# A change to a kernel

A Trainium2 kernel in raw Bass. Each change is traced through the code before it is run; then its result is given, and at the end why.

## The inputs

From the reference program:

~~~python
kernel_name = 'mk_adaln_d1_jaxref_r4_683526'
_drawn_inputs = setup_inputs
def setup_inputs(seed: int=0):
    np.random.seed(seed)
    _w = jnp.asarray
    def _L0_attn_setup():
        import jax, jax.numpy as jnp
        import numpy as np
        import math
        B, T, E = (1, 512, 256)
        H = 16
        D = E // H
        L = 64
        key = jax.random.key(seed)
        ks = jax.random.split(key, 7)
        s = lambda fan: 1.0 / math.sqrt(fan)
        return {'hidden_states': jax.random.normal(ks[0], (B, T, E), dtype=jnp.float32), 'Wq': jax.random.normal(ks[1], (E, E), dtype=jnp.float32) * s(E), 'Wk_down': jax.random.normal(ks[2], (L, E), dtype=jnp.float32) * s(E), 'Wv_down': jax.random.normal(ks[3], (L, E), dtype=jnp.float32) * s(E), 'q_to_latent': jax.random.normal(ks[4], (H, D, L), dtype=jnp.float32) * s(D), 'v_up': jax.random.normal(ks[5], (H, L, D), dtype=jnp.float32) * s(L), 'Wout': jax.random.normal(ks[6], (E, E), dtype=jnp.float32) * s(E)}
    _L0_attn_in = _L0_attn_setup()
    def _L0_ffn_setup():
        import jax, jax.numpy as jnp
        import numpy as np
        import math
        E = 16
        TOP_K = 2
        D = 256
        F = 1024
        SH = 512
        key = jax.random.key(seed)
        ks = jax.random.split(key, 10)
        s = lambda k, shape, fan: jax.random.normal(k, shape, jnp.float32) / np.sqrt(fan)
        return {'x': jax.random.normal(ks[0], (32, 64, D), jnp.float32), 'gate_w': s(ks[1], (E, D), D), 'up_w': s(ks[2], (E, F, D), D), 'up_b': s(ks[3], (E, F), D), 'gw': s(ks[4], (E, F, D), D), 'gb': s(ks[5], (E, F), D), 'down_w': s(ks[6], (E, D, F), F), 'down_b': s(ks[7], (E, D), F), 'sh_gate_w': s(ks[8], (SH, D), D), 'sh_up_w': s(ks[9], (SH, D), D), 'sh_down_w': s(jax.random.fold_in(key, 11), (D, SH), SH)}
    _L0_ffn_in = _L0_ffn_setup()
    _L0_c = _w((lambda *s: np.random.randn(*s).astype(np.float32) * 0.05)(8, 256))
    _L0_wmod = _w((lambda *s: np.random.randn(*s).astype(np.float32) * 0.05)(256, 6 * 256) * 256 ** (-0.5))
    _d = {'L0_attn_hidden_states': _L0_attn_in['hidden_states'], 'L0_attn_Wq': _L0_attn_in['Wq'], 'L0_attn_Wk_down': _L0_attn_in['Wk_down'], 'L0_attn_Wv_down': _L0_attn_in['Wv_down'], 'L0_attn_q_to_latent': _L0_attn_in['q_to_latent'], 'L0_attn_v_up': _L0_attn_in['v_up'], 'L0_attn_Wout': _L0_attn_in['Wout'], 'L0_ffn_gate_w': _L0_ffn_in['gate_w'], 'L0_ffn_up_w': _L0_ffn_in['up_w'], 'L0_ffn_up_b': _L0_ffn_in['up_b'], 'L0_ffn_gw': _L0_ffn_in['gw'], 'L0_ffn_gb': _L0_ffn_in['gb'], 'L0_ffn_down_w': _L0_ffn_in['down_w'], 'L0_ffn_down_b': _L0_ffn_in['down_b'], 'L0_ffn_sh_gate_w': _L0_ffn_in['sh_gate_w'], 'L0_ffn_sh_up_w': _L0_ffn_in['sh_up_w'], 'L0_ffn_sh_down_w': _L0_ffn_in['sh_down_w'], 'L0_c': _L0_c, 'L0_wmod': _L0_wmod}
    _x0 = _d['L0_attn_hidden_states']
    _d['L0_attn_hidden_states'] = jax.random.normal(jax.random.fold_in(jax.random.key(seed), 1), (8, 512, 256), dtype=_x0.dtype)
    del _x0
    return _d
def setup_inputs(seed=0):
    import zlib
    import numpy as np
    out = dict(_drawn_inputs(seed))
    spreads = {}
    factors = {'L0_ffn_up_b': 5.241, 'L0_ffn_gb': 5.091, 'L0_ffn_down_b': 6.25}
    for name, (base, spread) in spreads.items():
        noise = np.random.default_rng([zlib.crc32(name.encode()), seed]).standard_normal(out[name].shape)
        drawn = base * np.exp(spread * noise) if base else spread * noise
        out[name] = jnp.asarray(drawn.astype(out[name].dtype))
    for name, factor in factors.items():
        out[name] = (out[name] * factor).astype(out[name].dtype)
    return out
~~~

## The kernel

This version passes the check below. Parts that the changes do not touch are left out, as marked.

~~~python
from contextlib import ExitStack
import concourse.bass as bass
from concourse import mybir
ALU = mybir.AluOpType
ACT = mybir.ActivationFunctionType
F32 = mybir.dt.float32
F32R = mybir.dt.float32r
BF16 = mybir.dt.bfloat16
I32 = mybir.dt.int32
U32 = mybir.dt.uint32
NB = 8
T = 512
D = 256
NH = 16
DH = 16
NU = 16
NE = 16
# ... lines 18 to 22 left out
ROW = D + NE + D
SPAN = {0: (0, 512), 1: (512, 384), 3: (896, 128), 2: (1024, 256)}
MSPAN = {3: (0, 512), 2: (512, 384), 0: (896, 128), 1: (1024, 256)}
class Lane:
    def __init__(self, sem):
        self.sem, self.n, self.ops, self.seen = sem, 0, [], {}
    def wait(self, *marks):
        for m in marks:
            if m is None:
                continue
            sem, v = m
            if self.seen.get(sem.name, 0) < v:
                self.seen[sem.name] = v
                self.ops.append((None, sem, v))
    def do(self, f):
        self.n += 1
        self.ops.append((f, self.sem, 1))
        return (self.sem, self.n)
    def quiet(self, f):
        self.ops.append((f, None, 0))
    def dma(self, c, f):
        c.n += 16
        self.ops.append((f, c.sem, 16))
        return (c.sem, c.n)
    def last(self):
        return (self.sem, self.n)
# ... lines 49 to 59 left out
def block_program(nc, x, wq, wkd, wvd, q2l, vup, wo, gate, uw, ub, gw, gb, dw, db, sg, su, sd, ct, wmod,
                  cst, cpos, out):
    ctx = ExitStack()
    with ctx:
        def sem(name):
            return ctx.enter_context(nc.semaphore(name))
        def sb_in(stack, name, shape, dt=F32):
            return stack.enter_context(nc.sbuf_tensor(name, shape, dt))
        def dram(name, shape, dt=F32):
            return nc.dram_tensor(name, shape, dt).ap()
        PE, DVE, AC, PL, SP = (Lane(sem(n)) for n in ("s_pe", "s_dve", "s_act", "s_pool", "s_sp"))
        def count(name):
            return Count(sem(name))
        LB = ctx.enter_context(nc.psum_tensor("LB", [128, 1536], F32))
        MB = ctx.enter_context(nc.psum_tensor("MB", [128, 1536], F32))
        UB = ctx.enter_context(nc.psum_tensor("UB", [128, 512], F32))
        XB = ctx.enter_context(nc.psum_tensor("XB", [128, 512], F32))
        modD = dram("modD", [NB, 6, D])
        sdD = dram("sdD", [NU, 2, 128, 2, 512])
        udD = dram("udD", [NU, 2, 128, 512])
        rdD = dram("rdD", [NU, 8, 512])
        hD = dram("hD", [NB, 128, 2, 2, 512])
        xD = dram("xD", [NB, 128, 4, D])
        tab = dram("tab", [NB * T, ROW])
        tabv = tab.rearrange("(b k p) r -> b p k r", k=4, p=128)
        outv = out.rearrange("b (k p) d -> b p k d", p=128)
        out2 = out.rearrange("b t d -> (b t) d")
        xv = x.rearrange("b (k p) d -> b p k d", p=128)
        C = sb_in(ctx, "C", [128, 512])
        ident, Gm, Lm, iotaf = C[:, 0:128], C[:, 128:256], C[:, 256:384], C[:, 384:512]
        LG = sb_in(ctx, "LG", [128, 512])
        ubT = sb_in(ctx, "ubT", [128, NE, 8])
        gbT = sb_in(ctx, "gbT", [128, NE, 8])
# ... lines 93 to 118 stand in the diff
        grr = sb_in(pro, "grr", [128, 96])
        modS = sb_in(pro, "modS", [NB, 6 * D])
        modA = sb_in(pro, "modA", [NB, 2, D])
        modB = sb_in(pro, "modB", [NB, 2, D])
        WM = sb_in(pro, "WM", [128, 2, 3 * 512])
# ... lines 124 to 148 stand in the diff
        c_nm = [count(f"c_nm{i}") for i in range(2)]
        c_u = [count(f"c_u{i}") for i in range(2)]
        c_ur = [count(f"c_ur{i}") for i in range(2)]
        c_bt = [count(f"c_bt{i}") for i in range(2)]
        c_gt = count("c_gt")
        c_d8 = [count(f"c_d8{i}") for i in range(2)]
        c_rd = [count(f"c_rd{i}") for i in range(2)]
        c_h2, c_hd, c_xd = count("c_h2"), count("c_hd"), count("c_xd")
        raw = {"wq": wqr[:], "wo": wor[:]}
        kd, vd, q2, vu = (kdr[:, i, :] for i in range(4))
# ... lines 159 to 190 stand in the diff
        m = DVE.do(lambda e: e.tensor_scalar(sT, sT, 1.0, None, ALU.add))
        DVE.wait(m)
        m = DVE.do(lambda e: e.reciprocal(sT, sT))
# ... lines 194 to 259 stand in the diff
                f = (lambda e, i=i, c=c, a=a, b=b: e.matmul(ps, a(c), b(c), start=(i == 0), stop=(i == 5)))
                if i < 5:
                    PE.quiet(f)
                else:
                    m = PE.do(f)
            return m
        def stats(b, blocks, stt, mvt):
            for k in blocks:
                m = DVE.do(lambda e, k=k: e.bn_stats(stt[:, k, :], X[:, b % 4, k, :]))
            return m
        def moments(stt, mvt, rst, nmt, after, free):
            DVE.wait(after, free)
            for k in range(4):
                m = DVE.do(lambda e, k=k: e.bn_aggr(mvt[:, k, :], stt[:, k, :]))
# ... lines 274 to 280 stand in the diff
        def stats1(b):
            DVE.wait(m_xl[b], s.get("rs1"))
            s["s1", b] = stats(b, range(4), st, mv)
        def moments1(b):
            s["m1", b] = s["rs1"] = moments(st, mv, rs, nm1, s["s1", b], s.get(("xh", b - 1)))
        def scale1(b, half):
            AC.wait(s["m1", b], s.get(("hTp", b - 1)), m_xl[b])
            for k in (2 * half, 2 * half + 1):
# ... lines 289 to 325 stand in the diff
                for r, part in enumerate((0, 1, 0) if kind == 0 else (0, 0, 1)):
# ... lines 327 to 345 stand in the diff
            base = 64 * (u % 2)
            PE.wait(s["stack", u, k // 4])
            for bank, blocks in ((0, (3,)), (1, (2, 0)), (2, (1,))):
                PE.wait(mfree[bank])
                for i in blocks:
                    o, w = MSPAN[i]
                    m = PE.do(lambda e, i=i, o=o, w=w: e.matmul(MB[:, o:o + w], QS[base:base + 48, k, i * 128:(i + 1) * 128],
                                                               KS[base:base + 48, k, 0:w], start=True, stop=True))
                DVE.wait(m, s.get(("nmT", u - 1, k // 4)))
                for i in blocks:
                    o, w = MSPAN[i]
                    DVE.wait(s.get(("junk", i)))
                    mfree[bank] = s["junk", i] = DVE.do(lambda e, i=i, o=o, w=w: e.tensor_tensor_reduce(
                        junk[:, o:o + w], MB[:, o:o + w], MK[:, 512 - w:512], 1.0, -3e38, ALU.add, ALU.max,
                        NM[:, k // 4, 4 * (k % 4) + i:4 * (k % 4) + i + 1]))
            s["nm", u, k] = mfree[2]
            if k % 4 == 3:
# ... lines 363 to 374 stand in the diff
                m = SP.dma(c_nm[half], lambda e, r=r, src=src: e.dma_start(
                    QS[base + r:base + r + 1, 4 * half:4 * half + 4, :].rearrange("p h (i t) -> p (h i) t", t=128).bitcast(F32),
                    src[half][:].bitcast(F32)))
            s["nmd", u, half] = m
        def main(u, k):
            base = 64 * (u % 2)
            n = (8 * u + k)
            slot = n % NP
            PE.wait(s["stack", u, k // 4], s["nmd", u, k // 4])
            for bank, blocks in ((0, (0,)), (1, (1, 3)), (2, (2,))):
                PE.wait(lfree[bank])
                for j in blocks:
                    o, w = SPAN[j]
                    m = PE.do(lambda e, j=j, o=o, w=w: e.matmul(LB[:, o:o + w], KS[base:base + 50, k, j * 128:(j + 1) * 128],
# ... lines 389 to 391 left out
            s["main", u, k] = m
            AC.wait(m0, s.get(("pvn", n - NP)))
            lfree[0] = m1 = AC.do(lambda e: e.activation(P[slot][:, 0:512], LB[:, 0:512], ACT.Exp))
            AC.wait(m)
            m2 = AC.do(lambda e: e.activation(P[slot][:, 512:1280], LB[:, 512:1280], ACT.Exp))
            lfree[1] = lfree[2] = m2
            PL.wait(m2)
            d1 = P[slot][:, 0:1024].rearrange("p (a t) -> p a t", a=2)[:, :, 0:128]
            d2 = P[slot][:, 896:1152].rearrange("p (a t) -> p a t", a=2)
            for dd in (d1, d2):
                m = PL.do(lambda e, dd=dd: e.affine_select(out=dd, in_=dd, compare_op=ALU.is_ge, fill=0.0, base=0,
                                                          pattern=[[0, 2], [1, 128]], channel_multiplier=-1))
            s["P", n] = m
        def pv(u, g):
            b, c = u // 2, u % 2
            PE.wait(s["V", b, 0], s["V", b, 1], ufree[0])
            for h in range(4):
                PE.wait(s["P", 8 * u + 4 * g + h])
            for j in range(4):
                o, w = SPAN[j]
                for h in range(4):
                    slot = (8 * u + 4 * g + h) % NP
                    hd = 8 * c + 4 * g + h
                    m = PE.do(lambda e, j=j, o=o, w=w, h=h, slot=slot, hd=hd: e.matmul(
                        UB[32 * h:32 * h + 32, 128 * j:512], V[b % 2][:, j, hd, :], P[slot][:, o:o + w],
# ... lines 417 to 419 left out
            s["pv", u, g] = m
            AC.wait(m, s.get(("uw", u - 1, g)))
            m = ufree[0] = AC.do(lambda e: e.activation(Us[g][:], UB[:], ACT.Copy))
            SP.wait(m)
            s["uw", u, g] = SP.dma(c_u[g], lambda e: e.dma_start(udD[u, g], Us[g][:]))
        def denominators(u):
            SP.wait(s["uw", u, 0], s["uw", u, 1], s.get(("rdw", u - 2)))
            for g in range(2):
                src = udD[u, g].rearrange("(h r) (c t) -> h r c t", r=32, t=32)[:, DH, :, :]
                m = SP.dma(c_d8[u % 2], lambda e, g=g, src=src: e.dma_start(D8[u % 2][64 * g:64 * g + 64, :], src))
            s["d8", u] = m
        def inverses(u):
            DVE.wait(s["d8", u])
            m = DVE.do(lambda e: e.reciprocal(D8[u % 2][:], D8[u % 2][:]))
            SP.wait(m)
            s["rdw", u] = SP.dma(c_rd[u % 2], lambda e: e.dma_start(rdD[u].rearrange("h (c t) -> (h c) t", t=32), D8[u % 2][:]))
        def gather_heads(u):
            SP.wait(s["rdw", u], s.get(("norm", u - 2)))
            for g in range(2):
                src = udD[u, g].rearrange("(h r) t -> h r t", r=32)
                SP.dma(c_ur[u % 2], lambda e, g=g, src=src: e.dma_start(HT[u % 2][64 * g:64 * g + 64, :], src[:, 0:DH, :]))
            s["ur", u] = SP.dma(c_ur[u % 2], lambda e: e.dma_start(
                DN[u % 2][:], rdD[u].unsqueeze(1).broadcast_to([8, DH, 512])))
        def normalise(u):
            b, c = u // 2, u % 2
            PL.wait(s["ur", u], s.get(("hn", u - 1)))
            s["norm", u] = PL.do(lambda e: e.tensor_tensor(nf[:], HT[u % 2][:], DN[u % 2][:], ALU.mult))
        def split_heads(u):
            b, c = u // 2, u % 2
            m = s["norm", u]
            AC.wait(m, s.get(("out", b - 1, 1)))
# ... lines 451 to 466 stand in the diff
            m = s["x2p"] = s["x2", b, i] = PL.do(lambda e: e.tensor_tensor(xs, xs, tf[:], ALU.add))
        def stats2(b, i):
            DVE.wait(s["x2", b, i], s.get("rs2"))
            s["s2", b] = stats(b, (2 * i, 2 * i + 1), st2, mv2)
            if i == 1:
                SP.wait(s["x2", b, 0], s["x2", b, 1])
                s["xd", b] = SP.dma(c_xd, lambda e: e.dma_start(xD[b], X[:, b % 4, :, :]))
        def moments2(b):
            s["rs2"] = moments(st2, mv2, rs2, nm2, s["s2", b], s.get("th"))
        def scale2(b, half):
            AC.wait(s["rs2"], s.get(("h2", b - 1)))
            for k in (2 * half, 2 * half + 1):
                m = AC.do(lambda e, k=k: e.activation(th[:, k, :], X[:, b % 4, k, :], ACT.Identity, bias=nm2[:, k:k + 1],
                                                      scale=rs2[:, k:k + 1]))
            s["th"] = s["th", b, half] = m
        def shift2(b, half):
            ks = slice(2 * half, 2 * half + 2)
            PL.wait(s["th", b, half], s.get(("h2T", b - 1, 1)), s.get(("tabw", b - 1)), m_bt[b])
            m = PL.do(lambda e: e.tensor_tensor(th[:, ks, :], th[:, ks, :], BT[b % 2][:, 1:2, :].broadcast_to([128, 2, D]), ALU.mult))
            PL.wait(m)
            m = PL.do(lambda e: e.tensor_tensor(H2[:, ks, :], th[:, ks, :], BT[b % 2][:, 2:3, :].broadcast_to([128, 2, D]), ALU.add))
            s["h2", b] = m
            if half == 1:
                SP.wait(m)
# ... lines 491 to 546 stand in the diff
                    scale2(b - 2, 1)
                    if b + 2 < NB:
                        SP.wait(s["th", b - 2, 1])
                        load_x(b + 2, s["xd", b - 2])
                if old2 and k in (0, 2):
                    shift2(b - 2, k // 2)
            else:
# ... lines 554 to 562 stand in the diff
                    scores(b - 2)
                if old and k == 6:
                    moments2(b - 1)
                if old and k == 7:
# ... lines 567 to 572 stand in the diff
                if u + 1 < NU:
                    maxima(u + 1, k)
                if k == 4 and u < NU:
# ... lines 576 to 590 stand in the diff
            return sb_in(ctx, name, shape, dt)
        WG = [[sb(f"WG{i}{p}", [128, 2, F], F32R) for p in "hl"] for i in range(2)]
        WU = [[sb(f"WU{i}{p}", [128, 2, F], F32R) for p in "hl"] for i in range(2)]
        WD = [sb(f"WD{p}", [128, 8, D], F32R) for p in "hl"]
        WR = [sb(f"WR{i}", [128, 2048]) for i in range(2)]
        SIL = [sb(f"SIL{i}", [128, 512]) for i in range(2)]
        HF = [sb(f"HF{i}", [128, 512]) for i in range(2)]
        HTh, HTl = sb("HTh", [128, 8, 512], F32R), sb("HTl", [128, 8, 512], F32R)
        XT = [sb(f"XT{i}", [128, 2, 2, 512], F32R) for i in range(2)]
        EO = sb("EO", [128, 4, D])
        tb = [sb(f"tb{i}", [128, D]) for i in range(2)]
        DB = [sb(f"DB{i}", [128, D]) for i in range(2)]
# ... lines 603 to 608 left out
        XL = sb_in(B, "XL", [128, 4, D])
        GBt = [sb_in(B, f"GBt{i}", [128, D]) for i in range(2)]
        S = sb_in(B, "S", [128, 512])
# ... lines 612 to 619 left out
        XG = [sb(f"XG{i}", [128, 4, ROW]) for i in range(2)]
        c_wr = [count(f"c_wr{i}") for i in range(2)]
        c_xt = [count(f"c_xt{i}") for i in range(2)]
        c_xl, c_st, c_out, c_cp = count("c_xl"), count("c_st"), count("c_out"), count("c_cp")
        c_gb = [count(f"c_gb{i}") for i in range(2)]
        c_db = [count(f"c_db{i}") for i in range(2)]
        c_xg = [count(f"c_xg{i}") for i in range(2)]
        c_sc = count("c_sc")
        for lane in (PE, DVE, AC, PL, SP):
# ... lines 629 to 633 left out
        def piece(dst, src, k, n):
# ... lines 635 to 637 left out
            m = SP.dma(c_wr[i], lambda e: e.dma_start(WR[i][:, 0:k * n].rearrange("p (k n) -> p k n", k=k), src))
# ... lines 639 to 647 left out
            def cut(j):
                ks, cs = cuts[j]
                def f(free=None):
                    AC.wait(m, free)
                    mh = AC.do(lambda e: e.activation(dst[0][:, ks, cs], rv[:, ks, cs], ACT.Copy))
                    DVE.wait(m, mh, free)
                    ml = DVE.do(lambda e: e.tensor_tensor(dst[1][:, ks, cs], rv[:, ks, cs], dst[0][:, ks, cs].bitcast(F32),
                                                          ALU.subtract))
# ... lines 656 to 663 left out
        def glu(m, i, wg, wu, xt, ready, bg, bu, slot, hfree, mid):
            ps = (LB, MB)[i]
            PE.wait(ready, setfree[i][0])
            cs = slice(128 * m, 128 * m + 128)
            mg = terms3(ps[:, 0:512], lambda k: wg[0][:, k, cs], lambda k: wg[1][:, k, cs],
# ... lines 669 to 671 left out
            mu = terms3(ps[:, 512:1024], lambda k: wu[0][:, k, cs], lambda k: wu[1][:, k, cs],
                        lambda k: xt[:, 0, k, :], lambda k: xt[:, 1, k, :])
            AC.wait(mg, s.get(("hf", i)))
            ms = setfree[i][0] = AC.do(lambda e: e.activation(SIL[i][:], ps[:, 0:512], ACT.Silu, bias=bg))
            flush()
            DVE.wait(mu, ms, s.get(("ht", i)))
            mf = setfree[i][1] = s["hf", i] = DVE.do(lambda e: e.scalar_tensor_tensor(
                out=HF[i][:], in0=ps[:, 512:1024], scalar=bu, in1=SIL[i][:], op0=ALU.add, op1=ALU.mult))
            def split():
                AC.wait(mf, hfree)
                mh = AC.do(lambda e: e.activation(HTh[:, slot, :], HF[i][:], ACT.Copy))
                PL.wait(mf, mh, hfree)
# ... lines 684 to 687 left out
        def down(q, slots, last):
            ps = (LB, MB)[q % 2][:, 1024:1280]
# ... lines 690 to 707 left out
        def score_v():
            AC.wait(*ends)
# ... lines 710 to 721 left out
        def spread_v():
            DVE.wait(c["ST"])
            m = c["PT"] = DVE.do(lambda e: e.tensor_copy(PT[:], UB[:]))
            SP.wait(m)
            for k in range(4):
                dst = tab.rearrange("(b k p) r -> k p b r", k=4, p=128)[k, :, :, D:D + NE]
# ... lines 728 to 731 left out
        def bit(n):
            def v():
                if n < 29:
                    DVE.wait(c["mm"])
# ... lines 736 to 764 left out
        def tie_v():
            DVE.wait(c["mm"])
# ... lines 767 to 779 left out
        def pos_v():
# ... lines 781 to 783 left out
            DVE.wait(c["mm"])
# ... lines 785 to 793 left out
        def val_v():
            mt = c["tk"]
            DVE.wait(c["mm"])
# ... lines 797 to 816 left out
        def index(e_):
# ... lines 818 to 833 left out
            PL.wait(m, c["stored"], s.get(("eo", e_ - 2)))
# ... lines 835 to 839 left out
        def turn(e_, ck):
# ... lines 841 to 843 left out
            AC.wait(m, s.get(("glu", e_ - 2)))
            m1 = AC.do(lambda e: e.activation(XT[e_ % 2][:, 0, ck, :], XB[:], ACT.Copy))
            DVE.wait(m, m1)
# ... lines 847 to 850 left out
        for dst, src, k, n in (([w[:, :, 0:SH] for w in WG[1]], sg, 2, SH), ([w[:, :, 0:SH] for w in WU[1]], su, 2, SH),
                               ([w[:, 0:4, :] for w in WD], sd, 4, D)):
# ... lines 853 to 871 left out
        for b in range(NB):
# ... lines 873 to 895 left out
            for q in range(4):
                ps, m = down(q, [4 * (b % 2) + j for j in range(4)], None)
# ... lines 898 to 916 left out
        PL.wait(c["V4"], c["stored"], s["outb", NB - 1])
# ... lines 918 to 930 left out
        for e_ in range(NE):
# ... lines 932 to 958 left out
            PL.wait(scat[0])
            for q in range(4):
                ps, m = down(q, list(range(8)), None)
# ... lines 962 to 970 left out
                PL.wait(m)
# ... lines 972 to 982 left out
        PL.wait(scat[0])
# ... lines 984 to 999 left out
def constants():
    import numpy as np
    p = np.arange(128)
    cst = np.zeros((128, 512), np.float32)
# ... lines 1004 to 1013 left out
def kernel(**inputs):
# ... lines 1015 to 1021 left out
    cst, cpos = constants()
# ... lines 1023 to 1054 left out
~~~

## The check

Each version is built for the chip and then run in the instruction-level simulator with its race detector on. The run must end, and the outputs must be finite and agree with the reference within bounds. A version can fail by a data race, a semaphore race, a deadlock, NaN or inf, wrong values, a read of memory that it has not written, or a refusal by the build. The simulator fills memory that was never written with NaN and refuses most reads of bytes that still belong to an earlier tile. The race detector takes semaphore waits and drains, with what follows from them, as order. Queue order serves between TensorE's matmuls and transposes, except in the row-tile case below; on another engine it does not order a compute instruction's write after an earlier compute instruction's read, whatever the distance. It also counts as data races, when nothing orders them, two engines on one PSUM bank and 32-partition quadrant, reads included; two matmuls from different row tiles of one tiling mode into one bank and quadrant; and two Pool instructions in which different Q7 cores both read or both write the same 16 partitions, the cores being counted from each operand's start partition. A wait on an engine's compute instruction covers its earlier compute instructions. Most reads of SBUF or PSUM bytes last written under another tensor's name are refused, padding included.

## Change 1, to the kernel above

~~~diff
--- before.py
+++ after.py
@@ -93,26 +93,46 @@
         A = ExitStack()
         def sa(name, shape, dt=F32):
             return sb_in(A, name, shape, dt)
+        W = {"wo": (sa("woh", [128, 2, 256], F32R), sa("wol", [128, 2, 256], F32R))}
+        GPh, GPl = sa("GPh", [128, 2, 240], F32R), sa("GPl", [128, 2, 240], F32R)
+        X = sa("X", [128, 4, 4, D])
+        HT = [sa(f"HT{i}", [128, 512]) for i in range(2)]
+        DN = [sa(f"DN{i}", [128, 512]) for i in range(2)]
+        D8 = [sa(f"D8{i}", [128, 32]) for i in range(2)]
+        nf = sa("nf", [128, 512])
+        HNh = sa("HNh", [128, 2, 512], F32R)
+        HNl = sa("HNl", [128, 2, 512], F32R)
+        BT = [sa(f"BT{i}", [128, 3, D]) for i in range(2)]
+        tf = sa("tf", [128, 2, D])
+        th = sa("th", [128, 4, D])
+        H2 = sa("H2", [128, 4, D])
+        h2 = sa("h2", [128, 2, 2, 512], F32R)
+        halfc = sa("halfc", [128, 4])
+        st2 = sa("st2", [128, 4, 6])
+        mv2 = sa("mv2", [128, 4, 2])
+        rs2 = sa("rs2", [128, 4])
+        nm2 = sa("nm2", [128, 4])
+        for n in ("wq", "wk", "wv"):
+            W[n] = (sa(n + "h", [128, 2, 256], F32R), sa(n + "l", [128, 2, 256], F32R))
         MK = sa("MK", [128, 512])
-        W = {n: (sa(n + "h", [128, 2, 256], F32R), sa(n + "l", [128, 2, 256], F32R)) for n in ("wq", "wk", "wv", "wo")}
-        GPh, GPl = sa("GPh", [128, 2, 240], F32R), sa("GPl", [128, 2, 240], F32R)
         modT = sa("modT", [128, 2, 2, NB])
         QS = sa("QS", [128, 8, 512], F32R)
         KS = sa("KS", [128, 8, 512], F32R)
-        X = sa("X", [128, 4, 4, D])
         xh = sa("xh", [128, 4, D])
         st = sa("st", [128, 4, 6])
         mv = sa("mv", [128, 4, 2])
         rs = sa("rs", [128, 4])
-        halfc = sa("halfc", [128, 4])
         nm1 = sa("nm1", [128, 4])
-        nm2 = sa("nm2", [128, 4])
-        D8 = [sa(f"D8{i}", [128, 32]) for i in range(2)]
         hf = sa("hf", [128, 2, 512])
         hh = sa("hh", [128, 2, 512], F32R)
         hl = sa("hl", [128, 2, 512], F32R)
         ST = [sa(f"ST{i}", [128, 2, 512], F32R) for i in range(4)]
         V = [sa(f"V{i}", [128, 4, NH, 32]) for i in range(2)]
+        NM = sa("NM", [128, 2, 16])
+        NMh = [sa(f"NMh{i}", [16, 128], F32R) for i in range(2)]
+        NMl = [sa(f"NMl{i}", [16, 128], F32R) for i in range(2)]
+        junk = sa("junk", [128, 1280], BF16)
+        Us = [sa(f"Us{i}", [128, 512]) for i in range(2)]
         pro = ExitStack()
         wqr, wor = sb_in(pro, "wqr", [128, 512]), sb_in(pro, "wor", [128, 512])
         kdr = sb_in(pro, "kdr", [64, 4, 256])
@@ -124,25 +144,8 @@
         pro.close()
         NP = 6
         P = [sa(f"P{i}", [128, 1280]) for i in range(NP)]
-        NM = sa("NM", [128, 2, 16])
-        NMh = [sa(f"NMh{i}", [16, 128], F32R) for i in range(2)]
-        NMl = [sa(f"NMl{i}", [16, 128], F32R) for i in range(2)]
-        junk = sa("junk", [128, 1280], BF16)
-        Us = [sa(f"Us{i}", [128, 512]) for i in range(2)]
-        HT = [sa(f"HT{i}", [128, 512]) for i in range(2)]
-        DN = [sa(f"DN{i}", [128, 512]) for i in range(2)]
-        nf = sa("nf", [128, 512])
-        HNh = sa("HNh", [128, 2, 512], F32R)
-        HNl = sa("HNl", [128, 2, 512], F32R)
-        BT = [sa(f"BT{i}", [128, 3, D]) for i in range(2)]
-        tf = sa("tf", [128, 2, D])
-        th = sa("th", [128, 4, D])
-        st2 = sa("st2", [128, 4, 6])
-        mv2 = sa("mv2", [128, 4, 2])
-        rs2 = sa("rs2", [128, 4])
-        H2 = sa("H2", [128, 4, D])
-        h2 = sa("h2", [128, 2, 2, 512], F32R)
         c_in, c_mod, c_mr = count("c_in"), count("c_mod"), count("c_mr")
+        c_in0, c_in1, c_in2 = count("c_in0"), count("c_in1"), count("c_in2")
         c_x = [count(f"c_x{i}") for i in range(4)]
         c_w = [count(f"c_w{i}") for i in range(4)]
         c_q = [count(f"c_q{i}") for i in range(4)]
@@ -159,32 +162,46 @@
         gr = grr[:, 0:32]
         cT = grr[:, 32:48]
         sT = grr[:, 64:80]
-        m_c = SP.dma(c_mod, lambda e: e.dma_start(cT.rearrange("p (k b) -> p k b", k=2), ct.rearrange("(k p) b -> p k b", p=128)))
-        m_wm = SP.dma(c_mod, lambda e: e.dma_start(WM[:], wmod.rearrange("(k p) n -> p k n", p=128)))
-        SP.dma(c_in, lambda e: e.dma_start(C[:], cst))
-        m_xl = {}
+        m_xl, m_bt = {}, {}
         def load_x(b, free=None):
             SP.wait(free)
             m_xl[b] = SP.dma(c_x[b % 4], lambda e: e.dma_start(X[:, b % 4, :, :], xv[b]))
+        def load_bt(b, free=None):
+            SP.wait(free, m_modD)
+            for i, r in enumerate((2, 4, 3)):
+                m_bt[b] = SP.dma(c_bt[b % 2], lambda e, i=i, r=r: e.dma_start(
+                    BT[b % 2][:, i, :], modD[b, r:r + 1, :].broadcast_to([128, D])))
+            SP.dma(c_gt, lambda e: e.dma_start(tab[b * T:(b + 1) * T, D + NE:ROW], modD[b, 5:6, :].broadcast_to([T, D])))
+        wmv = wmod.rearrange("(k p) n -> p k n", p=128)
         load_x(0)
+        SP.dma(c_in0, lambda e: e.dma_start(cT.rearrange("p (k b) -> p k b", k=2), ct.rearrange("(k p) b -> p k b", p=128)))
+        m_wm = SP.dma(c_in0, lambda e: e.dma_start(WM[:, :, 0:512], wmv[:, :, 0:512]))
+        m_cst = SP.dma(c_in1, lambda e: e.dma_start(C[:], cst))
+        for dst, src in ((kd, wkd), (vd, wvd), (q2, q2l), (vu, vup)):
+            m_kv = SP.dma(c_in2, lambda e, dst=dst, src=src: e.dma_start(dst, src))
         for n, src in (("wq", wq), ("wo", wo)):
             SP.dma(c_in, lambda e, n=n, src=src: e.dma_start(raw[n].rearrange("p (k n) -> p k n", k=2), src.rearrange("(k p) n -> p k n", p=128)))
-        for dst, src in ((kd, wkd), (vd, wvd), (q2, q2l), (vu, vup)):
-            SP.dma(c_in, lambda e, dst=dst, src=src: e.dma_start(dst, src))
         SP.dma(c_in, lambda e: e.dma_start(gr.rearrange("p (k n) -> p k n", k=2), gate.rearrange("(k p) n -> p k n", p=128)))
         SP.dma(c_in, lambda e: e.dma_start(MK[:], cpos[:, 0:512]))
         SP.dma(c_in, lambda e: e.dma_start(ubT[:].rearrange("p e m -> p (e m)"), ub))
         m_in = SP.dma(c_in, lambda e: e.dma_start(gbT[:].rearrange("p e m -> p (e m)"), gb))
-        for b in range(1, 4):
+        load_x(1)
+        m_wm2 = SP.dma(c_mod, lambda e: e.dma_start(WM[:, :, 512:], wmv[:, :, 512:]))
+        for b in range(2, 4):
             load_x(b)
-        DVE.do(lambda e: e.memset(GPh[:].bitcast(F32), 0.0))
-        DVE.do(lambda e: e.memset(GPl[:].bitcast(F32), 0.0))
-        DVE.do(lambda e: e.memset(halfc[:], -0.5))
-        DVE.do(lambda e: e.memset(LG[:], 0.0))
+        m_half = PL.do(lambda e: e.memset(halfc[:], -0.5))
+        PL.wait(m_half)
+        m = PL.do(lambda e: e.memset(KS[32:64, :, :].bitcast(F32), 1.0))
+        PL.wait(m)
+        m_ks = PL.do(lambda e: e.memset(KS[96:128, :, :].bitcast(F32), 1.0))
+        PL.wait(m_ks)
         for i in range(2):
-            DVE.do(lambda e, i=i: e.memset(V[i][:], 1.0))
-        DVE.do(lambda e: e.memset(KS[32:64, :, :].bitcast(F32), 1.0))
-        m_ms = DVE.do(lambda e: e.memset(KS[96:128, :, :].bitcast(F32), 1.0))
+            m_vs = PL.do(lambda e, i=i: e.memset(V[i][:], 1.0))
+        PL.do(lambda e: e.memset(GPh[:].bitcast(F32), 0.0))
+        PL.do(lambda e: e.memset(GPl[:].bitcast(F32), 0.0))
+        m_gp = PL.do(lambda e: e.memset(LG[:], 0.0))
+        PL.wait(m_gp)
+        s = {}
         AC.wait(m_wm)
         m = AC.do(lambda e: e.activation(sT, cT, ACT.Exp, scale=-1.0))
         DVE.wait(m)
@@ -194,66 +211,59 @@
         DVE.wait(m)
         m_sT = DVE.do(lambda e: e.tensor_tensor(sT, sT, cT, ALU.mult))
         PE.wait(m_sT, m_wm)
-        for g in range(3):
-            for k in range(2):
-                m = PE.do(lambda e, g=g, k=k: e.matmul(LB[0:NB, g * 512:(g + 1) * 512], sT[:, 8 * k:8 * k + 8],
-                                                      WM[:, k, g * 512:(g + 1) * 512], start=(k == 0), stop=(k == 1)))
-        m_modp = m
         for c4 in range(4):
             for k in range(2):
                 m = PE.do(lambda e, c4=c4, k=k: e.matmul(UB[:, c4 * 8:c4 * 8 + 8], WM[:, k, c4 * 128:(c4 + 1) * 128],
                                                         sT[:, 8 * k:8 * k + 8], start=(k == 0), stop=(k == 1)))
-        DVE.wait(m, m_modp)
-        m = DVE.do(lambda e: e.tensor_copy(modT[:].rearrange("p a c b -> p (a c b)"), UB[:, 0:32]))
-        m_modT0 = m
-        DVE.wait(m)
-        m_modT = DVE.do(lambda e: e.tensor_scalar(modT[:, 1, :, :], modT[:, 1, :, :], 1.0, None, ALU.add))
-        m = DVE.do(lambda e: e.tensor_copy(modS[:], LB[0:NB, :]))
-        DVE.wait(m)
-        gates = modS[:].rearrange("p (a r d) -> p a r d", a=2, r=3)[:, :, 2, :]
-        m1 = DVE.do(lambda e: e.scalar_tensor_tensor(out=modA[:], in0=gates, scalar=-1.0, in1=gates, op0=ALU.mult, op1=ALU.max))
-        DVE.wait(m1)
-        DVE.do(lambda e: e.tensor_scalar(modA[:], modA[:], 0.25, None, ALU.max))
-        m2 = DVE.do(lambda e: e.tensor_scalar(modB[:], gates, 0.0, 2.0, ALU.is_ge, ALU.mult))
-        DVE.wait(m2)
-        m2 = DVE.do(lambda e: e.tensor_scalar(modB[:], modB[:], -1.0, None, ALU.add))
-        DVE.wait(m2)
-        DVE.do(lambda e: e.tensor_tensor(gates, modA[:], modB[:], ALU.mult))
-        m = DVE.do(lambda e: e.tensor_scalar(modS[:, 4 * D:5 * D], modS[:, 4 * D:5 * D], 1.0, None, ALU.add))
-        SP.wait(m)
-        m_modD = SP.dma(c_mr, lambda e: e.dma_start(modD.rearrange("b r d -> b (r d)"), modS[:]))
-        m_bt = {}
-        def load_bt(b, free=None):
-            SP.wait(free, m_modD)
-            for i, r in enumerate((2, 4, 3)):
-                m_bt[b] = SP.dma(c_bt[b % 2], lambda e, i=i, r=r: e.dma_start(
-                    BT[b % 2][:, i, :], modD[b, r:r + 1, :].broadcast_to([128, D])))
-            SP.dma(c_gt, lambda e: e.dma_start(tab[b * T:(b + 1) * T, D + NE:ROW], modD[b, 5:6, :].broadcast_to([T, D])))
-        load_bt(0)
-        load_bt(1)
-        PE.wait(m_in)
-        PE.wait(m)
+        m_modp = m
+        PE.wait(m_kv)
         for dst, (a, r) in ((0, (kd, q2)), (1, (vd, vu))):
             for c in range(2):
-                m = PE.do(lambda e, dst=dst, a=a, r=r, c=c: e.matmul(MB[:, dst * 512 + c * 256:dst * 512 + c * 256 + 256],
-                                                                    a[:, c * 128:(c + 1) * 128], r, start=True, stop=True))
-        DVE.wait(m, m_in, m_ms)
+                m_fold = PE.do(lambda e, dst=dst, a=a, r=r, c=c: e.matmul(
+                    MB[:, dst * 512 + c * 256:dst * 512 + c * 256 + 256], a[:, c * 128:(c + 1) * 128], r, start=True, stop=True))
         srcs = {"wk": MB[:, 0:512], "wv": MB[:, 512:1024], "wq": raw["wq"], "wo": raw["wo"]}
-        for n in ("wq", "wk", "wv", "wo"):
+        def split_weight(n):
+            DVE.wait(m_fold, m_in)
             h_, l_ = (W[n][i][:].rearrange("p k n -> p (k n)") for i in range(2))
-            s_ = srcs[n]
-            m = DVE.do(lambda e, h_=h_, s_=s_: e.tensor_copy(h_, s_))
-            DVE.wait(m)
-            m_w = DVE.do(lambda e, h_=h_, s_=s_, l_=l_: e.tensor_tensor(l_, s_, h_.bitcast(F32), ALU.subtract))
-        grv = gr.rearrange("p (k n) -> p k n", k=2)
-        m = DVE.do(lambda e: e.tensor_copy(GPh[:, :, 112:128], grv))
-        DVE.wait(m)
-        m_w = DVE.do(lambda e: e.tensor_tensor(GPl[:, :, 112:128], grv, GPh[:, :, 112:128].bitcast(F32), ALU.subtract))
-        xfree = [m_w]
-        ufree = [m_modT0]
-        lfree = [m, m, m]
-        mfree = [m_w, m_w, m_w]
-        s = {}
+            m = DVE.do(lambda e: e.tensor_copy(h_, srcs[n]))
+            DVE.wait(m)
+            return DVE.do(lambda e: e.tensor_tensor(l_, srcs[n], h_.bitcast(F32), ALU.subtract))
+        def column_mod():
+            DVE.wait(m_modp)
+            m = DVE.do(lambda e: e.tensor_copy(modT[:].rearrange("p a c b -> p (a c b)"), UB[:, 0:32]))
+            DVE.wait(m)
+            return m, DVE.do(lambda e: e.tensor_scalar(modT[:, 1, :, :], modT[:, 1, :, :], 1.0, None, ALU.add))
+        def split_gate():
+            grv = gr.rearrange("p (k n) -> p k n", k=2)
+            DVE.wait(m_in, m_gp)
+            m = DVE.do(lambda e: e.tensor_copy(GPh[:, :, 112:128], grv))
+            DVE.wait(m)
+            return DVE.do(lambda e: e.tensor_tensor(GPl[:, :, 112:128], grv, GPh[:, :, 112:128].bitcast(F32), ALU.subtract))
+        def row_mod():
+            PE.wait(m_wm2)
+            for g in range(3):
+                for k in range(2):
+                    m = PE.do(lambda e, g=g, k=k: e.matmul(LB[0:NB, g * 512:(g + 1) * 512], sT[:, 8 * k:8 * k + 8],
+                                                          WM[:, k, g * 512:(g + 1) * 512], start=(k == 0), stop=(k == 1)))
+            DVE.wait(m)
+            m = m_l = DVE.do(lambda e: e.tensor_copy(modS[:], LB[0:NB, :]))
+            DVE.wait(m)
+            gates = modS[:].rearrange("p (a r d) -> p a r d", a=2, r=3)[:, :, 2, :]
+            m = DVE.do(lambda e: e.scalar_tensor_tensor(out=modA[:], in0=gates, scalar=-1.0, in1=gates, op0=ALU.mult, op1=ALU.max))
+            DVE.do(lambda e: e.tensor_scalar(modB[:], gates, 0.0, 2.0, ALU.is_ge, ALU.mult))
+            DVE.wait(m)
+            DVE.do(lambda e: e.tensor_scalar(modA[:], modA[:], 0.25, None, ALU.max))
+            DVE.wait(DVE.last())
+            m = DVE.do(lambda e: e.tensor_scalar(modB[:], modB[:], -1.0, None, ALU.add))
+            DVE.wait(m)
+            DVE.do(lambda e: e.tensor_tensor(gates, modA[:], modB[:], ALU.mult))
+            m = DVE.do(lambda e: e.tensor_scalar(modS[:, 4 * D:5 * D], modS[:, 4 * D:5 * D], 1.0, None, ALU.add))
+            SP.wait(m)
+            return m_l, SP.dma(c_mr, lambda e: e.dma_start(modD.rearrange("b r d -> b (r d)"), modS[:]))
+        xfree = [None]
+        ufree = [None]
+        lfree = [None] * 3
+        mfree = [None] * 3
         def terms3(ps, lh, ll, rh, rl):
             seq = [(c, a, b) for c in range(2) for a, b in ((lh, rh), (lh, rl), (ll, rh))]
             for i, (c, a, b) in enumerate(seq):
@@ -274,7 +284,7 @@
             DVE.wait(m)
             DVE.do(lambda e: e.tensor_scalar(rst[:], mvt[:, :, 1], EPS, None, ALU.add))
             m = DVE.do(lambda e: e.tensor_scalar(nmt[:], mvt[:, :, 0], -1.0, None, ALU.mult))
-            PL.wait(m)
+            PL.wait(m, m_half)
             m = PL.do(lambda e: e.tensor_tensor(rst[:], rst[:], halfc[:], ALU.pow))
             PL.wait(m)
             return PL.do(lambda e: e.tensor_tensor(nmt[:], nmt[:], rst[:], ALU.mult))
@@ -289,37 +299,39 @@
                 m = AC.do(lambda e, k=k: e.activation(xh[:, k, :], X[:, b % 4, k, :], ACT.Identity, bias=nm1[:, k:k + 1],
                                                       scale=rs[:, k:k + 1]))
             s["xh", b] = m
-        def hT(b, c):
-            PE.wait(s["xh", b], xfree[0])
+        def hT(b, c, bk=0):
+            ps, free = ((XB, xfree), (UB, ufree))[bk]
+            PE.wait(s["xh", b], free[0], m_cst)
             for k in range(4):
-                m = PE.do(lambda e, k=k: e.transpose(XB[:, k * 128:(k + 1) * 128], xh[:, k, c * 128:(c + 1) * 128], ident))
+                m = PE.do(lambda e, k=k: e.transpose(ps[:, k * 128:(k + 1) * 128], xh[:, k, c * 128:(c + 1) * 128], ident))
             s["hTp", b] = m
             AC.wait(m, s.get(("hs", b - 1, c)), m_modT)
-            m = xfree[0] = AC.do(lambda e: e.activation(hf[:, c, :], XB[:], ACT.Identity, bias=modT[:, 0, c, b:b + 1],
+            m = free[0] = AC.do(lambda e: e.activation(hf[:, c, :], ps[:], ACT.Identity, bias=modT[:, 0, c, b:b + 1],
                                                         scale=modT[:, 1, c, b:b + 1]))
             DVE.wait(m, s.get(("proj", b - 1)))
             m = DVE.do(lambda e: e.tensor_copy(hh[:, c, :], hf[:, c, :]))
             PL.wait(m, s.get(("proj", b - 1)))
             s["hs", b, c] = PL.do(lambda e: e.tensor_tensor(hl[:, c, :], hf[:, c, :], hh[:, c, :].bitcast(F32), ALU.subtract))
-        def qk(b, c, kind):
+        def qk(b, c, kind, bk=0):
+            ps, free = ((XB, xfree), (UB, ufree))[bk]
             u = 2 * b + c
             sl = 2 * (u % 2) + kind
             wh, wl = W["wk" if kind else "wq"]
-            PE.wait(s["hs", b, 0], s["hs", b, 1], xfree[0])
-            m = terms3(XB[:], lambda k: wh[:, k, c * 128:(c + 1) * 128], lambda k: wl[:, k, c * 128:(c + 1) * 128],
+            PE.wait(s["hs", b, 0], s["hs", b, 1], free[0])
+            m = terms3(ps[:], lambda k: wh[:, k, c * 128:(c + 1) * 128], lambda k: wl[:, k, c * 128:(c + 1) * 128],
                        lambda k: hh[:, k, :], lambda k: hl[:, k, :])
             sc = 1.0 if kind else 0.125
             AC.wait(m, s.get(("stw", u - 2, kind)))
-            m1 = AC.do(lambda e: e.activation(ST[sl][:, 0, :], XB[:], ACT.Copy, scale=sc))
+            m1 = AC.do(lambda e: e.activation(ST[sl][:, 0, :], ps[:], ACT.Copy, scale=sc))
             DVE.wait(m1, m)
-            m2 = xfree[0] = DVE.do(lambda e: e.scalar_tensor_tensor(out=ST[sl][:, 1, :], in0=XB[:], scalar=sc,
+            m2 = free[0] = DVE.do(lambda e: e.scalar_tensor_tensor(out=ST[sl][:, 1, :], in0=ps[:], scalar=sc,
                                                                    in1=ST[sl][:, 0, :].bitcast(F32), op0=ALU.mult, op1=ALU.subtract))
             SP.wait(m1, m2)
             s["stw", u, kind] = SP.dma(c_w[sl], lambda e: e.dma_start(sdD[u, kind], ST[sl][:].bitcast(F32)))
             s["proj", b] = m
         def stack(u, half):
             base = 64 * (u % 2)
-            SP.wait(s["stw", u, 0], s["stw", u, 1], s.get(("main", u - 2, 4 * half + 3)), m_ms)
+            SP.wait(s["stw", u, 0], s["stw", u, 1], s.get(("main", u - 2, 4 * half + 3)), m_ks)
             hs = slice(4 * half, 4 * half + 4)
             for kind, dst in ((0, QS), (1, KS)):
                 src = sdD[u, kind].rearrange("(h d) k t -> k d h t", d=DH)
@@ -327,19 +339,20 @@
                     m = SP.dma(c_q[2 * (u % 2) + half], lambda e, r=r, part=part, dst=dst, src=src: e.dma_start(
                         dst[base + 16 * r:base + 16 * r + 16, hs, :].bitcast(F32), src[part, :, hs, :]))
             s["stack", u, half] = m
-        def vproj(b, i):
-            PE.wait(s["hs", b, 0], s["hs", b, 1], xfree[0])
+        def vproj(b, i, bk=0):
+            ps, free = ((XB, xfree), (UB, ufree))[bk]
+            PE.wait(s["hs", b, 0], s["hs", b, 1], free[0])
             wh, wl = W["wv"]
             for j in range(2):
                 t0 = (2 * i + j) * 128
-                m = terms3(XB[:, j * 256:(j + 1) * 256], lambda k, t0=t0: hh[:, k, t0:t0 + 128],
+                m = terms3(ps[:, j * 256:(j + 1) * 256], lambda k, t0=t0: hh[:, k, t0:t0 + 128],
                            lambda k, t0=t0: hl[:, k, t0:t0 + 128], lambda k: wh[:, k, :], lambda k: wl[:, k, :])
-            AC.wait(m, s.get(("pv", 2 * (b - 2) + 1, 1)), m_ms)
+            AC.wait(m, s.get(("pv", 2 * (b - 2) + 1, 1)), m_vs)
             for j in range(2):
                 k2 = 2 * i + j
                 mm = AC.do(lambda e, k2=k2, j=j: e.activation(V[b % 2][:, k2, :, 0:DH],
-                                                             XB[:, j * 256:(j + 1) * 256].rearrange("p (h d) -> p h d", d=DH), ACT.Copy))
-            xfree[0] = mm
+                                                             ps[:, j * 256:(j + 1) * 256].rearrange("p (h d) -> p h d", d=DH), ACT.Copy))
+            free[0] = mm
             s["V", b, i] = mm
             s["proj", b] = m
         def maxima(u, k):
@@ -363,12 +376,12 @@
                 s["nmall", u, k // 4] = list(mfree)
         def put_max(u, half):
             base = 64 * (u % 2)
-            PE.wait(*s["nmall", u, half], s["nm", u, 4 * half + 3], ufree[0])
-            m = s["nmT", u, half] = PE.do(lambda e: e.transpose(UB[0:16, 0:128], NM[:, half, :], ident))
+            PE.wait(*s["nmall", u, half], s["nm", u, 4 * half + 3])
+            m = s["nmT", u, half] = PE.do(lambda e: e.transpose(MB[0:16, 1280:1408], NM[:, half, :], ident))
             AC.wait(m, s.get(("nmd", u - 1, half)))
-            m1 = AC.do(lambda e: e.activation(NMh[half][:], UB[0:16, 0:128], ACT.Copy, scale=-1.0))
+            m1 = AC.do(lambda e: e.activation(NMh[half][:], MB[0:16, 1280:1408], ACT.Copy, scale=-1.0))
             DVE.wait(m1, m)
-            m2 = ufree[0] = DVE.do(lambda e: e.scalar_tensor_tensor(out=NMl[half][:], in0=UB[0:16, 0:128], scalar=-1.0,
+            m2 = mfree[2] = DVE.do(lambda e: e.scalar_tensor_tensor(out=NMl[half][:], in0=MB[0:16, 1280:1408], scalar=-1.0,
                                                                    in1=NMh[half][:].bitcast(F32), op0=ALU.mult, op1=ALU.subtract))
             SP.wait(m1, m2, s.get(("main", u - 2, 4 * half + 3)))
             for r, src in ((48, NMh), (49, NMl)):
@@ -451,16 +464,17 @@
             mh = AC.do(lambda e: e.activation(HNh[:, c, :], nf[:], ACT.Copy))
             PL.wait(mh, s.get(("out", b - 1, 1)))
             s["hn", u] = PL.do(lambda e: e.tensor_tensor(HNl[:, c, :], nf[:], HNh[:, c, :].bitcast(F32), ALU.subtract))
-        def outproj(b, i):
+        def outproj(b, i, bk=0):
+            ps, free = ((XB, xfree), (UB, ufree))[bk]
             wh, wl = W["wo"]
-            PE.wait(s["hn", 2 * b], s["hn", 2 * b + 1], xfree[0])
+            PE.wait(s["hn", 2 * b], s["hn", 2 * b + 1], free[0])
             for j in range(2):
                 t0 = (2 * i + j) * 128
-                m = terms3(XB[:, j * 256:(j + 1) * 256], lambda k, t0=t0: HNh[:, k, t0:t0 + 128],
+                m = terms3(ps[:, j * 256:(j + 1) * 256], lambda k, t0=t0: HNh[:, k, t0:t0 + 128],
                            lambda k, t0=t0: HNl[:, k, t0:t0 + 128], lambda k: wh[:, k, :], lambda k: wl[:, k, :])
             s["out", b, i] = m
             DVE.wait(m, m_bt[b], s.get("x2p"))
-            m = xfree[0] = DVE.do(lambda e: e.tensor_tensor(tf[:], XB[:].rearrange("p (k d) -> p k d", k=2),
+            m = free[0] = DVE.do(lambda e: e.tensor_tensor(tf[:], ps[:].rearrange("p (k d) -> p k d", k=2),
                                                             BT[b % 2][:, 0:1, :].broadcast_to([128, 2, D]), ALU.mult))
             PL.wait(m)
             xs = X[:, b % 4, 2 * i:2 * i + 2, :]
@@ -491,56 +505,77 @@
                 s["tabw", b] = SP.dma(c_h2, lambda e: e.dma_start(tabv[b][:, :, 0:D], H2[:]))
                 if b + 2 < NB:
                     load_bt(b + 2, m)
-        def h2T(b, c):
-            PE.wait(s["h2", b], xfree[0])
+        def h2T(b, c, bk=0):
+            ps, free = ((XB, xfree), (UB, ufree))[bk]
+            PE.wait(s["h2", b], free[0])
             for k in range(4):
-                m = PE.do(lambda e, k=k: e.transpose(XB[:, k * 128:(k + 1) * 128], H2[:, k, c * 128:(c + 1) * 128], ident))
+                m = PE.do(lambda e, k=k: e.transpose(ps[:, k * 128:(k + 1) * 128], H2[:, k, c * 128:(c + 1) * 128], ident))
             s["h2T", b, c] = m
             AC.wait(m, s.get(("sc", b - 1)), s.get(("hd", b - 1)))
-            m1 = AC.do(lambda e: e.activation(h2[:, 0, c, :], XB[:], ACT.Copy))
+            m1 = AC.do(lambda e: e.activation(h2[:, 0, c, :], ps[:], ACT.Copy))
             DVE.wait(m1, m)
-            m = s["h2s", b, c] = xfree[0] = DVE.do(lambda e: e.tensor_tensor(h2[:, 1, c, :], XB[:], h2[:, 0, c, :].bitcast(F32), ALU.subtract))
-        def scores(b):
-            PE.wait(s["h2s", b, 0], s["h2s", b, 1], xfree[0])
+            m = s["h2s", b, c] = free[0] = DVE.do(lambda e: e.tensor_tensor(h2[:, 1, c, :], ps[:], h2[:, 0, c, :].bitcast(F32), ALU.subtract))
+        def scores(b, bk=0):
+            ps, free = ((XB, xfree), (UB, ufree))[bk]
+            PE.wait(s["h2s", b, 0], s["h2s", b, 1], free[0])
             o = 112 - 16 * b
-            m = s["sc", b] = terms3(XB[:], lambda k: GPh[:, k, o:o + 128], lambda k: GPl[:, k, o:o + 128],
+            m = s["sc", b] = terms3(ps[:], lambda k: GPh[:, k, o:o + 128], lambda k: GPl[:, k, o:o + 128],
                                     lambda k: h2[:, 0, k, :], lambda k: h2[:, 1, k, :])
             DVE.wait(m, s.get("lg"))
-            s["lg"] = xfree[0] = DVE.do(lambda e: e.tensor_tensor(LG[:], LG[:], XB[:], ALU.add))
+            s["lg"] = free[0] = DVE.do(lambda e: e.tensor_tensor(LG[:], LG[:], ps[:], ALU.add))
             SP.wait(s["h2s", b, 1])
             s["hd", b] = SP.dma(c_hd, lambda e: e.dma_start(hD[b], h2[:].bitcast(F32)))
-        for b in range(2):
-            stats1(b)
-            moments1(b)
-            scale1(b, 0)
-            scale1(b, 1)
-            if b == 0:
-                hT(0, 0)
-                hT(0, 1)
+        stats1(0)
+        moments1(0)
+        m, m_modT = column_mod()
+        ufree[0] = m
+        scale1(0, 0)
+        scale1(0, 1)
         for c in range(2):
-            qk(0, c, 0)
-            qk(0, c, 1)
+            hT(0, c, c)
+        split_weight("wq")
+        m_qk = split_weight("wk")
+        PE.wait(m_qk)
+        for c in range(2):
+            qk(0, c, 0, 0)
+            qk(0, c, 1, 1)
             stack(c, 0)
             stack(c, 1)
-        vproj(0, 0)
-        vproj(0, 1)
-        hT(1, 0)
-        hT(1, 1)
+        m_v = split_weight("wv")
+        mfree[0] = mfree[1] = mfree[2] = m_v
+        stats1(1)
+        moments1(1)
+        scale1(1, 0)
+        scale1(1, 1)
+        PE.wait(m_v)
         for k in range(8):
             maxima(0, k)
+            if k == 0:
+                vproj(0, 0, 0)
+            if k == 1:
+                vproj(0, 1, 1)
+            if k in (2, 3):
+                hT(1, k - 2, k - 2)
             if k == 4:
                 put_max(0, 0)
+        m, m_modD = row_mod()
+        lfree[0] = lfree[1] = lfree[2] = m
+        split_weight("wo")
+        m_w = split_gate()
+        load_bt(0)
+        load_bt(1)
         AC.wait(m_w, m_modD)
+        PE.wait(m_w)
         def chores(u, k):
             b = u // 2
             new, old, old2 = b + 1 < NB, 1 <= b <= NB, 2 <= b <= NB + 1
             if u % 2 == 0:
                 if new and k < 4:
-                    qk(b + 1, k // 2, k % 2)
+                    qk(b + 1, k // 2, k % 2, int(k == 2))
                 if new and k in (4, 5):
-                    vproj(b + 1, k - 4)
+                    vproj(b + 1, k - 4, 0)
                 if old2 and k in (6, 7):
-                    h2T(b - 2, k - 6)
+                    h2T(b - 2, k - 6, int(k == 6))
                 if b + 2 < NB and k in (5, 6, 7):
                     (lambda: stats1(b + 2), lambda: moments1(b + 2), lambda: scale1(b + 2, 0))[k - 5]()
                 if old2 and k == 0:
@@ -554,9 +589,9 @@
                 if b + 2 < NB and k == 0:
                     scale1(b + 2, 1)
                 if b + 2 < NB and k in (1, 2):
-                    hT(b + 2, k - 1)
+                    hT(b + 2, k - 1, int(k == 2))
                 if old and k in (3, 4):
-                    outproj(b - 1, k - 3)
+                    outproj(b - 1, k - 3, 0)
                 if old and k in (4, 5):
                     stats2(b - 1, k - 4)
                 if old2 and k == 5:
@@ -567,6 +602,10 @@
                     scale2(b - 1, 0)
         for u in range(NU + 4):
             for k in range(8):
+                if k == 1 and u < NU:
+                    put_max(u, 1)
+                if k == 5 and u + 1 < NU:
+                    put_max(u + 1, 0)
                 chores(u, k)
                 if u < NU:
                     main(u, k)
@@ -576,15 +615,11 @@
                     pv(u, 0)
                 if k == 0 and 1 <= u <= NU:
                     pv(u - 1, 1)
-                if k == 1 and u < NU:
-                    put_max(u, 1)
-                if k == 5 and u + 1 < NU:
-                    put_max(u + 1, 0)
                 if 1 <= u <= NU and k in (1, 3, 4, 6, 7):
                     {1: denominators, 3: inverses, 4: gather_heads, 6: normalise, 7: split_heads}[k](u - 1)
                 if k in (3, 7) and 2 <= u + 2 < NU:
                     stack(u + 2, k // 4)
-        counts = [c_in, c_mod, c_mr, c_gt, c_h2, c_hd, c_xd] + c_x + c_w + c_q + c_nm + c_u + c_ur + c_bt + c_d8 + c_rd
+        counts = [c_in, c_in0, c_in1, c_in2, c_mod, c_mr, c_gt, c_h2, c_hd, c_xd] + c_x + c_w + c_q + c_nm + c_u + c_ur + c_bt + c_d8 + c_rd
         ends = [q.last() for q in (PE, DVE, AC, PL)] + [(c.sem, c.n) for c in counts]
         A.close()
         def sb(name, shape, dt=F32):
~~~

### Trace

1. Hunks in order.
- Allocation: stack `A` is reordered. `NM`, `NMh`, `NMl`, `junk`, `Us`, `HT`, `DN`, `nf`, `HN*`, `BT`, `tf`, `th`, `H2`, `h2` and `st2` move ahead of `pro`.
- After `pro.close()` only `P[0..5]` remain. Semaphores `c_in0..2` are new.
- Loads are regrouped and `WM` is split into columns 0:512 (`c_in0`) and 512: (`c_mod`). All memsets move from DVE to Pool.
- Prologue compute becomes functions `split_weight`, `column_mod`, `split_gate` and `row_mod`. The free lists start as `None`.
- `moments`: Pool also waits `m_half`.
- `hT`, `qk`, `vproj`, `outproj`, `h2T` and `scores` take `bk`, choosing `XB`/`xfree` or `UB`/`ufree`. `stack` waits `m_ks`, `vproj` waits `m_vs`.
- `put_max` moves to `MB[0:16, 1280:1408]` and sets `mfree[2]`.
- The prologue order is new, some chores use `bk=1`, `put_max` comes before `chores`, and `counts` is extended.

2. Space. The same tiles exist, and the ones moved ahead of `pro` do not overlap the prologue tiles. The old and new totals are unchanged after `pro.close()`. The prologue tiles take 2+2+4+0.4+6+2+2+12 ≈ 30.4 KiB, against 30 KiB for six `P` tiles of 5120 bytes, so the peak grows by under 1 KiB. The `P` tiles now cover nearly all the prologue bytes: `wqr`, `wor`, `kdr`, `grr`, `modS`, `modA`, `modB`, `WM`.

3. Is a `P` write ordered after the last prologue reads? `AC.wait(m_w, m_modD)` precedes every `main`. `m_w` is the last DVE instruction of `split_gate`, so it covers the reads of `wor`, `gr`, `modA` and `modB`. Those follow `DVE.wait(m)` on the `row_mod` matmuls, which read `sT` and `WM`. `m_modD` covers the DMA read of `modS`. That closes it.

4. DMA counts. `c_in0` carries two DMAs, and `m_wm` is 32, the full count. `c_in1` has one, waited at 16. `c_in2` has four, so `m_kv` is 64. `c_in` carries wq, wo, gate, MK, ub and gb, so `m_in` is 96. `c_mod` has one, 16. Every wait names the full count of what is in flight, so no wait can be met by a partial set.

5. Pool memsets. Marks on `s_pool` are halfc 1, KS low 2, KS high 3, V 4 and 5, GPh 6, GPl 7, LG 8. Waits separate 1, 2 and 3 from each other and from the V memsets. Marks 4 to 8 all start at partition 0 over 128 partitions, so each core keeps its own 16 partitions. `PL.wait(m_gp)` ends the group. `stack` overwrites `KS[32:48]` after `m_ks`. `split_gate` waits `m_gp`, and `scores` reads `LG` later on DVE, behind that same wait.

6. Prologue PSUM. `column_mod` reads `UB[:, 0:32]` after `m_modp` and sets `ufree[0]`. `hT(0,1,1)` waits it before its transposes, and `m_cst` covers `ident`. The four `c4` groups in `UB` run one after another, so each `start` clears bits only of finished groups. The fold writes `MB` banks 0 and 1 after `m_kv`. `split_weight("wv")` is the last read, and `mfree` is set to `m_v` before `maxima(0,0)`. `MK` is covered by `DVE.wait(m_fold, m_in)`. `LB` has no user before `row_mod`, and `lfree` then takes `m_l`.

7. Weight readiness. `PE.wait(m_qk)` covers both wq and wk because DVE wrote wq earlier. `PE.wait(m_v)` precedes `vproj`, and `PE.wait(m_w)` precedes `outproj` and `scores`. `hT(1,·)` writes `hh` after `s["proj",0]`, the last matmul of `vproj(0,1,1)`. `load_bt(0)` is called after `m_modD` is assigned.

8. `put_max` in `MB` bank 2. Columns 1280:1408 lie in 1024:1536, shared with `MSPAN[1]` at 1024:1280. `put_max(0,0)` follows `maxima(0,4)`, whose bank 2 block is a matmul, then a DVE reduce that sets `mfree[2]`. The transpose waits `nmall[0,0]` and `nm[0,3]`, which are marks of `maxima(0,3)`. Does anything order it after the reduce of `maxima(0,4)`? The removed wait was `ufree[0]`, and no wait on the current `mfree[2]` replaced it.

9. Run k = 4 by hand. PE waits `mfree[0]` from k=3 and issues matmul i=3. It waits `mfree[1]` from k=3 and issues i=2 and i=0. It waits `mfree[2]` from k=3 and issues i=1 into `MB[:, 1024:1280]`. Next on PE is `transpose(MB[0:16, 1280:1408], ...)`. The highest DVE mark PE has seen is the bank 2 reduce of k=3. `hT(1,1,1)` at k=3 waited `ufree[0]`, an ACT mark of `vproj(0,1,1)`, which is older. The DVE reduce `tensor_tensor_reduce(junk, MB[:, 1024:1280], ...)` of k=4 waits only the matmul. It reads bank 2 on all four quadrants while the transpose writes bank 2, quadrant 0, and the ACT copy into `NMh` then reads it. The Trainium skill, "PSUM — Partial Sum Buffer", states that two engines on one bank and quadrant collide even at disjoint columns, reads included. The check counts that as a data race. The left-out lines after `if k % 4 == 3:` end at `s["nmall", ...] = list(mfree)` and run at k=3, before this. Nothing closes the pair.

10. The steady state has the same shape. `put_max(u+1,0)` at k=5 follows `maxima(u+1,4)` with waits only on k=3 marks, unless `main(u,4)` or `pv(u,0)` carries a later DVE mark. `maxima` is issued after `main` in the trip, and `pv` waits `ufree[0]` and Pool marks from earlier work. `put_max(u,1)` at k=1 follows `maxima(u+1,0)` in the same way.

11. The reverse direction is closed. `mfree[2] = m2` makes the next bank 2 matmul wait the `NMl` read, which waited `m1`, and on DVE it comes after the k=4 reduce.

12. `UB` sharing in the loop. `qk(b+1,1,0,1)`, `h2T(·,0,1)`, `hT(·,1,1)` and `pv` each wait `ufree[0]` and set it to the last reader. In `qk` and `h2T` DVE waits `m1` before reading. The chain is unbroken. All PE waits name marks issued earlier in program order, so no cycle forms.

13. `row_mod` on DVE. The `modB` write and the `modA` max are followed by `DVE.wait(DVE.last())`, which covers both. The final writes to `gates` follow a wait on the `modB` add, so the earlier reads of `gates` are ordered. `SP.wait(m)` on the last DVE mark covers both `modS` updates.

14. Weighing. The build has no new illegal operand: Pool memsets touch SBUF only, and the transpose output starts at partition 0. Semaphore counts are full, and the prologue aliasing is closed. The missing order of steps 8 and 9 exists on every schedule, as no semaphore links the transpose and ACT copy to the DVE reduce in `MB` bank 2. The forecast is a PSUM bank race, first at `put_max(0, 0)` in the prologue.

Verdict before the run: it fails with a data race (chance of passing: 4 in 100).

### Result

The version failed with a data race.

~~~text
PsumBankConflict: PSUM bank conflict (core 0): DVE READ(MB) and the earlier PE WRITE(MB) both use PSUM bank 5, partitions 0-31, and nothing orders them: the earlier instruction is PE instruction #97 and engine DVE is only synchronized with PE instructions through #96.
Prior Instruction I-8942 :  PE Matmult out=[dt.float32@MB_set+1280:[[1536, 16], [1, 128]]] in=[dt.float32@C_set:[[512, 128], [1, 128]], dt.float32@NM_set:[[32, 128], [1, 16]]] start_tensor_calc=True stop_tensor_calc=True is_transpose=True tile_size=(128, 32) tile_position=(0, 0)  update:S[s_pe]++1
Current Instruction I-4895 : DVE TENSOR_TENSOR_REDUCE_ADD_MAX wait:S[s_dve]>=54 out=[dt.bfloat16@junk_set+1024:[[1280, 128], [1, 256]], dt.float32@NM_set+17:[[32, 128], [1, 1]]] in=[dt.float32@MB_set+1024:[[1536, 128], [1, 256]], dt.float32@MK_set+256:[[512, 128], [1, 256]], -300000000000000000000000000000000000000, 1] isa_opcode=174 verify=True op_name=TENSOR_TENSOR_REDUCE_ADD_MAX rd1_en=True subdim=0 shape=CustomDveShape.TTSS imm2=0.0 row=1 perf_max=0 stateful=False 
~~~

## Trying a fix

Steps 8 and 9 found it: PE #97 is the transpose of `put_max(0, 0)` into `MB` column 1280, and the reduce into `NM_set+17` is k = 4, block 1. The transpose has to wait for that reduce, which `mfree[2]` names at each call.

~~~diff
--- before.py
+++ after.py
@@ -377,5 +377,5 @@
         def put_max(u, half):
             base = 64 * (u % 2)
-            PE.wait(*s["nmall", u, half], s["nm", u, 4 * half + 3])
+            PE.wait(*s["nmall", u, half], s["nm", u, 4 * half + 3], mfree[2])
             m = s["nmT", u, half] = PE.do(lambda e: e.transpose(MB[0:16, 1280:1408], NM[:, half, :], ident))
             AC.wait(m, s.get(("nmd", u - 1, half)))
~~~

The added mark orders the transpose after the latest bank 2 reader, in the prologue and at k = 1 and k = 5 of the loop. The ACT copy follows through `m`, and `mfree[2] = m2` still guards the next matmul. The mark always belongs to an earlier instruction, so no cycle arises; no count or space changes. A second fault in the rearranged prologue or the `UB` sharing remains the main risk. Chance of passing: 88 in 100.

The patched version passed the check.

The run confirms that the added wait closes the missing order, and the loop calls passed with it; the patched version was not run on a chip. It cures the fault. It gives up the overlap of the transpose, and of the PE work queued behind it, with the latest bank 2 reduce. Another place to mend is the call: `put_max` straight after the `maxima` of k = 3 or 7, untested.

## Why change 1 failed

The deciding rule is stated by the check and by the Trainium skill, "PSUM — Partial Sum Buffer": two engines whose accesses to one bank and 32-partition quadrant are not ordered can collide even at disjoint columns. Before the change the transpose wrote `UB`, which `maxima` never touches.

A run on a chip could go wrong as well (not tried): by that page, overlapping accesses raise `PSUM_COLLISION` and readers mostly get wrong data.

The trace in hindsight. Steps 8 and 9 decided it: they name the transpose, the k=4 reduce and the absent wait on the current `mfree[2]`.

Two clauses of step 9 are false, without effect on the verdict. It calls the lines after `if k % 4 == 3:` left out, but that branch is the single line `s["nmall", u, k // 4] = list(mfree)`, which stands in the diff and adds no wait. Its "waits only the matmul" is short as well: the reduce also waits on `s.get(("junk", i))`, the `s_dve` wait in the message, which orders nothing against the transpose.

Step 10's loop case is not in the message; the same repaired line covers it.

To carry over. When a PSUM output moves into spare columns of a bank already in use, check that every access of another engine to the same bank and quadrant is ordered against the new write and the reads of it, directly or through other waits. A mark saved on an earlier trip may be older than the latest such access.
